# A change to a kernel

A Trainium2 kernel in Tile. Each change is traced through the code before it is run; then its result is given, and at the end why.

## The inputs

The reference program's inputs, by name, type and shape:

~~~text
x: float32 [4, 512, 128, 64]
L0_conv_ln_attn_g: float32 [8192]
L0_conv_ln_attn_b: float32 [8192]
L0_conv_ln_freq_g: float32 [8192]
L0_conv_ln_freq_b: float32 [8192]
L0_conv_ln_time_g: float32 [8192]
L0_conv_ln_time_b: float32 [8192]
L0_conv_Wk: float32 [8192, 64]
L0_conv_Wv: float32 [8192, 64]
L0_conv_Wr: float32 [8192, 64]
L0_conv_Wo: float32 [64, 8192]
L0_conv_w_decay: float32 [64]
L0_conv_freq_W: float32 [64, 64, 3]
L0_conv_freq_b: float32 [64]
L0_conv_time_W: float32 [8192, 1, 3]
L0_conv_time_b: float32 [8192]
L0_conv_time_ln_g: float32 [8192]
L0_conv_time_ln_b: float32 [8192]
L0_conv_ffn_W1: float32 [64, 256]
L0_conv_ffn_b1: float32 [256]
L0_conv_ffn_W2: float32 [256, 64]
L0_conv_ffn_b2: float32 [64]
L1_conv_w_real: float32 [64, 128, 128]
L1_conv_w_imag: float32 [64, 128, 128]
~~~

## The kernel

This version passes the check below.

~~~python
from contextlib import ExitStack
import numpy as np
import concourse.bass as bass
import concourse.tile as tile
from concourse import mybir
from concourse.masks import make_identity
from concourse._compat import with_exitstack
F32 = mybir.dt.float32
AF = mybir.ActivationFunctionType
ALU = mybir.AluOpType
PSUM = bass.MemoryType.PSUM
DRAM = bass.MemoryType.DRAM
P = 128
T = 512
NF = 128
H = 64
D = NF * H
NCH = D // P
SL = 512
NS = D // SL
NPR = NCH // 2
NT = T // P
S = 64
FF = 4 * H
M = 128
KMA = 25
HALO = KMA // 2
TURN = 16
MODES = np.concatenate([np.arange(0, M, 4), np.arange(2, M, 4), np.arange(1, M, 2)])
IMAG = np.roll(MODES, H)
HALVES = np.arange(D).reshape(-1, 2, 2, 2, H)
HALVES[:, 1] = HALVES[:, 1, :, ::-1].copy()
HALVES = HALVES.reshape(D)
EPS = 1e-5
G1, B1, G2, B2, G3, B3, TB, G4, B4, W0, W1, W2 = range(12)
@with_exitstack
def conv_seq_kernel(
    ctx: ExitStack,
    tc: tile.TileContext,
    x: bass.AP,
    xt: bass.AP,
    vecs: bass.AP,
    wkvr: bass.AP,
    wo: bass.AP,
    wdec: bass.AP,
    wconv: bass.AP,
    fbias: bass.AP,
    w1: bass.AP,
    fb1: bass.AP,
    w2: bass.AP,
    fb2: bass.AP,
    wri: bass.AP,
    dftv: bass.AP,
    dftd: bass.AP,
    dfte: bass.AP,
    idfte: bass.AP,
    idfto: bass.AP,
    avg: bass.AP,
    avgh: bass.AP,
    out: bass.AP,
):
    B = x.shape[0]
    dram = ctx.enter_context(tc.tile_pool(name="dram", bufs=1, space=DRAM))
    x4 = [dram.tile([T, D], F32, tag=f"x4_{b}", name=f"x4_{b}") for b in range(B)]
    layer0(tc, dram, x, xt, vecs, wkvr, wo, wdec, wconv, fbias, w1, fb1, w2, fb2, x4)
    layer1(tc, x4, wri, dftv, dftd, dfte, idfte, idfto, avg, avgh, out)
@with_exitstack
def layer0(ctx, tc, dram, x, xt, vecs, wkvr, wo, wdec, wconv, fbias, w1, fb1, w2, fb2, x4):
    nc = tc.nc
    B = x.shape[0]
    x2d = [dram.tile([NCH, P, T], F32, tag=f"x2_{b}", name=f"x2_{b}") for b in range(B)]
    tod = [dram.tile([NCH, P, T], F32, tag=f"to_{b}", name=f"to_{b}") for b in range(B)]
    cgd = dram.tile([NCH, 2, P], F32, tag="cgd", name="cgd")
    decay = ctx.enter_context(tc.tile_pool(name="decay", bufs=1))
    fr = ctx.enter_context(tc.tile_pool(name="fr", bufs=3))
    const = ctx.enter_context(tc.tile_pool(name="const", bufs=1))
    bk = ctx.enter_context(tc.tile_pool(name="bk", bufs=2))
    rowp = ctx.enter_context(tc.tile_pool(name="rowp", bufs=1))
    tiny = ctx.enter_context(tc.tile_pool(name="tiny", bufs=2))
    ps_a = ctx.enter_context(tc.tile_pool(name="ps_a", bufs=1, space=PSUM))
    ps_c = ctx.enter_context(tc.tile_pool(name="ps_c", bufs=1, space=PSUM))
    ps_s = ctx.enter_context(tc.tile_pool(name="ps_s", bufs=1, space=PSUM))
    ps_m = ctx.enter_context(tc.tile_pool(name="ps_m", bufs=1, space=PSUM))
    ps_p = ctx.enter_context(tc.tile_pool(name="ps_p", bufs=1, space=PSUM))
    def two(pool, tag):
        return pool.tile([P, 2, SL], F32, tag=tag, name=tag)
    ident = const.tile([P, P], F32, name="ident")
    make_identity(nc, ident)
    mhalf = const.tile([P, NT], F32, name="mhalf")
    nc.gpsimd.memset(mhalf, -0.5)
    ones = const.tile([P, 32], F32, name="ones")
    nc.gpsimd.memset(ones, 1.0)
    pick = const.tile([P, 2], F32, name="pick")
    nc.gpsimd.memset(pick, 0.0)
    for q in range(4):
        nc.gpsimd.memset(pick[32 * q : 32 * q + 1, q % 2 : q % 2 + 1], 1.0 / D)
    onesd = const.tile([P, 1], F32, name="onesd")
    nc.gpsimd.memset(onesd, 1.0 / D)
    def load(name, src):
        t = const.tile(list(src.shape), F32, name=name)
        nc.scalar.dma_start(t, src)
        return t
    vec = load("vec", vecs)
    wc_sb = load("wc_sb", wconv)
    dec = load("dec", wdec)
    fb_sb = load("fb_sb", fbias)
    w1_sb = load("w1_sb", w1)
    fb1_sb = load("fb1_sb", fb1)
    w2_sb = load("w2_sb", w2)
    fb2_sb = load("fb2_sb", fb2)
    sel = const.tile([P, 2, 2, S], F32, name="sel")
    for k in range(2):
        for i in range(2):
            nc.vector.tensor_copy(sel[:, k, i, :], ident[:, k * S : (k + 1) * S])
    nc.scalar.activation(dec, dec, AF.Exp)
    nc.scalar.activation(dec, dec, AF.Exp, scale=-1.0)
    decb = decay.tile([P, T], F32, name="decb")
    nc.vector.tensor_copy(decb, dec.to_broadcast([P, T]))
    cgs = [const.tile([P, P], F32, name=f"cg{k}") for k in range(3)]
    for cg in cgs:
        nc.gpsimd.memset(cg, 0.0)
    at_one = const.tile([P, 2], F32, name="at_one")
    nc.vector.tensor_reduce(at_one[:, 0:1], ident.rearrange("p (q k) -> p q k", k=32)[:, :, 1], mybir.AxisListType.X, ALU.add)
    nc.vector.tensor_scalar(at_one[:, 1:2], at_one[:, 0:1], -1.0, 1.0, ALU.mult, ALU.add)
    tb_all = vec[:, TB, :]
    fix = vec[:, G3 : B3 + 1, :].rearrange("p k c -> p c k")
    AHEAD = 14
    halves = [slice(0, H), slice(H, P)]
    def neighbours(q, c):
        return (c - 1, q), (c + 1, 1 - q)
    def rows_of(q, d):
        return 1 - q if d < 0 else q
    def prepare():
        both = rowp.tile([P, SL], F32, tag="rg", name="both")[:, 0:P].rearrange("p (k c) -> p k c", k=2)
        pcs = two(ps_c, "c"), two(ps_m, "m")
        for k, v in ((0, G2), (1, B2)):
            for r in range(2):
                for q in range(2):
                    j = r if q == 0 else 1 - r
                    o, src = pcs[r][:, k, 0:NCH], vec[:, v, :]
                    at = slice(2 * q + j, NCH, 4)
                    nc.tensor.matmul(
                        o[:, at], lhsT=wc_sb[:, q, 0:P], rhs=src[:, at], start=q == 0, stop=True,
                        skip_group_check=True,
                    )
                for q in range(2):
                    j = r if q == 0 else 1 - r
                    for d, n in neighbours(q, 0):
                        first, last = 2 * q + j, 2 * q + j + NCH - 4
                        first, last = first + 4 * (first + d < 0), last - 4 * (last + d >= NCH)
                        qn = (first + d) // 2 % 2
                        rs = halves[rows_of(qn, d)]
                        nc.tensor.matmul(
                            pcs[r][halves[n], k, first : last + 1 : 4], lhsT=wc_sb[rs, qn, P:],
                            rhs=vec[rs, v, first + d : last + d + 1 : 4], start=False, stop=True,
                            skip_group_check=True,
                        )
        for r in range(2):
            for q in range(2):
                at = slice(2 * q + (r if q == 0 else 1 - r), NCH, 4)
                nc.vector.tensor_scalar_mul(both[:, 0, at], pcs[r][:, 0, at], -1.0)
                nc.vector.tensor_scalar(both[:, 1, at], pcs[r][:, 1, at], fb_sb, None, ALU.add)
        pg = two(ps_c, "c")
        nc.tensor.transpose(pg[:, 0, 0:P], both.rearrange("p k c -> p (k c)"), ident)
        cgt = rowp.tile([P, SL], F32, tag="state", name="cgt")[:, 0:P]
        nc.vector.tensor_copy(cgt, pg[:, 0, 0:P])
        for k in range(2):
            nc.scalar.dma_start(cgd[:, k, :], cgt[k * NCH : (k + 1) * NCH, :])
        t012 = rowp.tile([P, SL], F32, tag="rg", name="t012")[:, 0 : 3 * NCH].rearrange("p (k c) -> p k c", k=3)
        t0, t1, t2 = t012[:, 0, :], t012[:, 1, :], t012[:, 2, :]
        nc.vector.tensor_tensor(t0, vec[:, W0, :], vec[:, B3, :], ALU.mult)
        nc.vector.tensor_tensor(t1, vec[:, W1, :], vec[:, B3, :], ALU.mult)
        nc.vector.tensor_tensor(t1, t1, t0, ALU.add)
        nc.vector.tensor_tensor(t2, vec[:, W2, :], vec[:, B3, :], ALU.mult)
        nc.vector.tensor_tensor(t2, t2, t1, ALU.add)
        nc.vector.tensor_tensor(tb_all, vec[:, TB, :], t2, ALU.add)
        for k in (W0, W1, W2):
            nc.vector.tensor_tensor(vec[:, k, :], vec[:, k, :], vec[:, G3, :], ALU.mult)
        nc.vector.tensor_scalar_mul(fix[:, :, 0], t1, -1.0)
        nc.vector.tensor_scalar_mul(fix[:, :, 1], t0, -1.0)
    sums = {}
    def rsqrt(rs, var):
        nc.gpsimd.tensor_scalar(rs, var, EPS, None, ALU.add)
        nc.gpsimd.tensor_tensor(rs, rs, mhalf, ALU.pow)
    def cols(name):
        return tiny.tile([P, NT], F32, tag=name, name=name)
    def spread(ps, col):
        for t in range(NT):
            nc.tensor.matmul(
                ps[:, t * P : (t + 1) * P], lhsT=col[:, t : t + 1].to_broadcast([P, P]), rhs=ident,
                start=True, stop=True,
            )
    def add_up(st, i, pair, squares, first, last):
        for j in range(2):
            for k, src in ((0, pair), (1, squares)):
                q = 2 * j + k
                nc.tensor.matmul(
                    st[32 * q : 32 * q + 32, :], lhsT=ones, rhs=src[:, j, :],
                    start=first, stop=last,
                )
    def finish(st, bank, tag):
        s_sb = rowp.tile([P, SL], F32, tag="s", name="s_sb")
        nc.scalar.copy(s_sb, st)
        yield CHAIN
        pm = bank()
        for t in range(NT):
            nc.tensor.matmul(
                pm[:, 2 * t : 2 * t + 2], lhsT=s_sb[:, t * P : (t + 1) * P], rhs=pick,
                start=True, stop=True,
            )
        me = tiny.tile([P, NT, 2], F32, tag=f"me{tag}", name="me")
        nc.vector.tensor_copy(me.rearrange("p t k -> p (t k)"), pm[:, 0 : 2 * NT])
        return me[:, :, 0], me[:, :, 1]
    def moments(mean, square, tag):
        var, rs, mrs = cols(f"var{tag}"), cols(f"rs{tag}"), cols(f"mrs{tag}")
        nc.vector.tensor_tensor(var, mean, mean, ALU.mult)
        nc.vector.tensor_tensor(var, square, var, ALU.subtract)
        rsqrt(rs, var)
        nc.vector.tensor_tensor(mrs, mean, rs, ALU.mult)
        return rs, mrs
    def rows(bank, a, b, names):
        both = rowp.tile([P, 2, SL], F32, tag=names, name=names)
        for k, col in enumerate((a, b)):
            pb = bank()
            spread(pb, col)
            nc.scalar.copy(both[:, k, :], pb)
            yield CHAIN
        return both[:, 0, :], both[:, 1, :]
    def pair_of(row):
        return row.unsqueeze(1).to_broadcast([P, 2, SL])
    def load_x(b, i):
        xp = fr.tile([P, 2, SL], F32, tag="xp", name="xp")
        nc.sync.dma_start(xp, xt[b, 2 * i : 2 * i + 2].rearrange("c p t -> p c t"))
        return xp
    def spare(tag, n):
        return fr.tile([P, 2, n], F32, tag=tag, name=tag, bufs={"z": 4, "wx": 2}.get(tag, 3))
    def c_bank():
        return two(ps_c, "c")
    def of_a():
        return two(ps_a, "a")[:, 0, :]
    def of_p():
        return ps_p.tile([P, SL], F32, tag="p", name="p")
    projected = {}
    scanned = {}
    carried = {}
    causal = {}
    scale = {}
    opened = {}
    ahead = {}
    begin = {}
    free_s = [True]
    feeding = [False]
    held = [False]
    narrowly = set()
    unscanned = [True]
    def project(b):
        pa = two(ps_m, "m") if b == 1 else two(ps_a, "a")
        held[0] = b == 1
        if b == 0:
            psum_w = ps_p.tile([P, SL], F32, tag="p", name="psum_w")
        stt = rowp.tile([P, NT, NS, 6], F32, tag="stt", name="stt")
        def token_major(i, xk):
            s, h = i // 2, i % 2 * 2
            nc.sync.dma_start(
                xk, x[b, h * P : (h + 2) * P, s * SL : (s + 1) * SL].rearrange("(t p) d -> p t d", p=P)
            )
            return xk
        def statistics(i, xk):
            s, h = i // 2, i % 2 * 2
            for t in range(2):
                stats = nc.vector.bn_stats(stt[:, h + t, s, :], xk[:, t, :])
                if b > 1:
                    tc.keep_in_program_order(stats)
        def weights(i):
            if i < NPR:
                w = spare("wx", 4 * S + SL).rearrange("p k n -> p (k n)")[:, 0 : 16 * S]
                w = w.rearrange("p (c s) -> p c s", c=4)
                nc.sync.dma_start(w, wkvr[2 * i : 2 * i + 4, :, 0 : 4 * S].rearrange("c p s -> p c s"))
                for k in range(2):
                    ws[i + k] = w[:, 2 * k : 2 * k + 2, :]
        def scale_weights(i, wq, pinned=False):
            for j in range(2):
                w = wq[:, j, 0 : 3 * S]
                scaled = nc.vector.tensor_scalar_mul(w, w, vec[:, G1, 2 * i + j : 2 * i + j + 1])
                if pinned:
                    tc.keep_in_program_order(scaled)
        ws, xps, xks = {}, {}, {}
        if b > 1:
            weights(0)
            scale_weights(0, ws[0])
            xps[0] = load_x(b, 0)
        for i in range(NPR):
            first, last = i == 0, i == NPR - 1
            if b > 1:
                xks[i] = token_major(i, two(bk, "sq" if i % 2 else "x2"))
                if i % 2 == 0:
                    weights(i + 2)
                if not last:
                    xps[i + 1] = load_x(b, i + 1)
                wq, xp = ws.pop(i), xps.pop(i)
                for k in (i - 2, NPR - 2, NPR - 1) if last else (i - 2,):
                    if k in xks:
                        statistics(k, xks.pop(k))
            else:
                if unscanned[0]:
                    wq, xk = two(fr, "x1")[:, :, 0 : 4 * S + 3], spare("z", SL)
                else:
                    both = spare("wx", 4 * S + SL)
                    wq, xk = both[:, :, 0 : 4 * S], both[:, :, 4 * S :]
                n = 4 * S + 2 * (b == 0)
                nc.sync.dma_start(wq[:, :, 0 : n], wkvr[2 * i : 2 * i + 2, :, 0 : n].rearrange("c p s -> p c s"))
                xp = load_x(b, i)
                token_major(i, xk)
            if b == 0:
                nc.gpsimd.memset(wq[:, :, n:], 1.0)
                for j in range(2):
                    c = 2 * i + j
                    w = wq[:, j, :]
                    nc.tensor.matmul(
                        psum_w[0 : S + 2, 0 : 4 * S + 3], lhsT=w[:, 3 * S : 4 * S + 2], rhs=w,
                        start=c == 0, stop=c == NCH - 1,
                    )
            if b < 2:
                scale_weights(i, wq)
                statistics(i, xk)
            elif not last:
                scale_weights(i + 1, ws[i + 1], True)
            for j in range(2):
                for k in range(2):
                    nc.tensor.matmul(
                        pa[:, k, :], lhsT=wq[:, j, k * P : (k + 1) * P], rhs=xp[:, j, :],
                        start=first and j == 0, stop=last and j == 1,
                    )
                yield 1.0
        kvrg = rowp.tile([P, 2, SL], F32, tag="kvrg", name="kvrg")
        nc.scalar.copy(kvrg, pa)
        held[0] = False
        projected[b] = (kvrg, stt, psum_w) if b == 0 else (kvrg, stt)
    def scan(b):
        kvrg, stt, *left = projected.pop(b)
        bank = of_p if b == 1 else of_a
        rs, sq = cols("rs1"), cols("sq1")
        mean = cols("mean1")
        var = cols("var1")
        mv = tiny.tile([P, NT, 2], F32, tag="mv", name="mv")
        for t in range(NT):
            nc.vector.bn_aggr(mv[:, t, :], stt[:, t, :, :])
        nc.vector.tensor_copy(mean, mv[:, :, 0])
        nc.vector.tensor_tensor(sq, mean, mean, ALU.mult)
        nc.vector.tensor_tensor(sq, sq, mv[:, :, 1], ALU.add)
        nc.vector.tensor_copy(var, mv[:, :, 1])
        rsqrt(rs, var)
        if b == 0:
            psum_w, = left
            w_sb = rowp.tile([P, SL], F32, tag="rg", name="w_sb")
            nc.vector.tensor_copy(w_sb[0 : S + 2, 0 : 4 * S + 3], psum_w[0 : S + 2, 0 : 4 * S + 3])
            twice = rowp.tile([P, SL], F32, tag="state", name="twice")
            t4 = twice[S : S + 2, 0 : 6 * S].rearrange("p (q i s) -> p q i s", i=2, s=S)
            for i in range(2):
                nc.vector.tensor_copy(t4[:, :, i, :], w_sb[S : S + 2, 0 : 3 * S].rearrange("p (q s) -> p q s", s=S))
            pw = bank()
            for q in range(3):
                nc.tensor.matmul(
                    pw[:, 2 * q : 2 * q + 2], lhsT=twice[S : S + 2, 2 * S * q : 2 * S * (q + 1)],
                    rhs=ident[S : S + 2, S : S + 2], start=True, stop=True,
                )
            pq = pw[:, P : P + S + 3]
            nc.tensor.matmul(
                pq, lhsT=sel[0:S, 0, :, :].rearrange("p i s -> p (i s)"), rhs=w_sb[0:S, 3 * S : 4 * S + 3],
                start=True, stop=True,
            )
            gw = sums["gw"] = const.tile([P, 3], F32, name="gw")
            bw = sums["bw"] = const.tile([P, 3], F32, name="bw")
            pw3 = pw[:, 0:6].rearrange("p (q k) -> p q k", k=2)
            nc.vector.tensor_scalar_mul(gw, pw3[:, :, 0], -1.0)
            nc.vector.tensor_copy(bw, pw3[:, :, 1])
            qo = sums["qo"] = const.tile([P, S + 1], F32, name="qo")
            nc.vector.tensor_copy(qo[S:P, 0:S], pq[S:P, 0:S])
            nc.vector.tensor_scalar_mul(qo[S:P, S:], pq[S:P, S + 2 :], 1.0 / D)
        gw, bw, qo = sums["gw"], sums["bw"], sums["qo"]
        rb, mb = yield from rows(bank, rs, mean, "rm" if b > 1 else "rm3")
        if b == 0:
            kv = two(fr, "x1")
        else:
            kv = spare("wx", 4 * S + SL)[:, :, 0:SL]
        for k in range(2):
            pk = bank()
            nc.tensor.matmul(
                pk, lhsT=sel[:, k, :, :].rearrange("p i s -> p (i s)"), rhs=kvrg[:, 0, :],
                start=True, stop=True,
            )
            nc.vector.scalar_tensor_tensor(kv[:, k, :], mb, gw[:, k : k + 1], pk, ALU.mult, ALU.add)
            nc.vector.tensor_tensor(kv[:, k, :], kv[:, k, :], rb, ALU.mult)
            yield CHAIN
        pr = bank()
        nc.tensor.matmul(
            pr, lhsT=sel[0:S, 0, :, :].rearrange("p i s -> p (i s)"), rhs=kvrg[0:S, 1, :],
            start=True, stop=True,
        )
        rg = rowp.tile([P, SL], F32, tag="rg", name="rg")
        nc.vector.scalar_tensor_tensor(rg, mb, gw[:, 2:3], pr, ALU.mult, ALU.add)
        nc.vector.tensor_tensor(rg, rg, rb, ALU.mult)
        nc.scalar.activation(rg, rg, AF.Sigmoid, bias=bw[:, 2:3])
        nc.vector.tensor_scalar(kv[:, 1, :], kv[:, 1, :], bw[:, 1:2], None, ALU.add)
        nc.vector.scalar_tensor_tensor(kv[:, 0, :], kv[:, 0, :], bw[:, 0:1], kv[:, 1, :], ALU.add, ALU.mult)
        state = rowp.tile([P, SL], F32, tag="state", name="state")
        nc.vector.tensor_tensor_scan(state, decb, kv[:, 0, :], 0.0, ALU.mult, ALU.add)
        rst = rowp.tile([P, SL], F32, tag="rst", name="rst", bufs=2)
        nc.vector.tensor_tensor(rst, rg, state, ALU.mult)
        yield CHAIN
        pq = bank()
        nc.tensor.matmul(pq[S:P, :], lhsT=qo[S:P, 0:S], rhs=rst[S:P, :], start=True, stop=True)
        hs = rowp.tile([P, SL], F32, tag="rg", name="hs")
        nc.vector.scalar_tensor_tensor(hs[S:P, :], kvrg[S:P, 1, :], 2.0, pq[S:P, :], ALU.mult, ALU.add)
        nc.vector.tensor_tensor(hs[S:P, :], hs[S:P, :], rst[S:P, :], ALU.mult)
        yield CHAIN
        pe = bank()
        for t in range(NT):
            tt = slice(t * P, (t + 1) * P)
            nc.tensor.matmul(pe[:, t : t + 1], lhsT=rst[S:P, tt], rhs=qo[S:P, S:], start=True, stop=True)
            nc.tensor.matmul(pe[:, NT + t : NT + t + 1], lhsT=hs[S:P, tt], rhs=onesd[S:P, :], start=True, stop=True)
        mean2 = cols("mean2")
        nc.vector.tensor_tensor(mean2, pe[:, 0:NT], mean, ALU.add)
        nc.vector.tensor_tensor(sq, pe[:, NT : 2 * NT], sq, ALU.add)
        rs, mrs = moments(mean2, sq, 2)
        scanned[b] = rst, rs, mrs
        unscanned[0] = False
        yield CHAIN
    def attend_and_convolve(b):
        rst, rs, mrs = scanned.pop(b)
        rb, mb = yield from rows(of_a, rs, mrs, "rm4" if b == 1 else "rm")
        nc.vector.tensor_scalar(mb, mb, at_one[:, 1:2], at_one[:, 0:1], ALU.mult, ALU.add)
        x1s, zs, ws, cvs, waiting = {}, {}, {}, {}, {}
        def attend(i):
            xp = load_x(b, i)
            wo_sb = fr.tile([P, P], F32, tag="wo", name="wo_sb")
            nc.sync.dma_start(wo_sb, wo[:, i, :])
            at = two(ps_a, "a")
            for j in range(2):
                for hs in halves:
                    nc.tensor.matmul(
                        at[hs, j, :], lhsT=wo_sb[halves[j], hs], rhs=rst[halves[j], :], start=True, stop=True
                    )
            x1 = x1s[i] = fr.tile([P, 2, SL], F32, tag="x1", name="x1")
            nc.vector.tensor_tensor(x1, at, xp, ALU.add)
            z = fr.tile([P, 2, SL], F32, tag="z", name="z", bufs=4)
            for j in range(2):
                zs[2 * i + j] = z[:, j, :]
            nc.vector.tensor_tensor(z, x1, pair_of(rb), ALU.mult)
        def scaled(i):
            for j in range(2):
                at = H * (j ^ i % 2)
                nc.sync.dma_start(cgs[i % 3][at : at + 2, :], cgd[2 * i + j])
            wcs = fr.tile([P, 2, P + H], F32, tag="wcs", name="wcs")
            for j in range(2):
                c = 2 * i + j
                ws[c] = wcs[:, j, :]
                nc.scalar.mul(wcs[:, j, :], wc_sb[:, i % 2, :], vec[:, G2, c : c + 1])
        def around(i):
            cv = cvs[i] = c_bank() if i % 2 or held[0] else two(ps_m, "m")
            for j in range(2):
                rs = halves[j ^ i % 2]
                for hs in halves:
                    nc.tensor.matmul(
                        cv[hs, j, :], lhsT=cgs[i % 3][rs, hs], rhs=mb[rs, :], start=True, stop=False
                    )
            for j in range(2):
                c = 2 * i + j
                for n, h in neighbours(i % 2, c):
                    if 0 <= n < NCH:
                        rs = halves[rows_of(n // 2 % 2, n - c)]
                        nc.tensor.matmul(
                            cv[halves[h], j, :], lhsT=ws[n][rs, P:], rhs=zs[n][rs, :], start=False, stop=False
                        )
        def convolve(i):
            cv = cvs.pop(i)
            for j in range(2):
                c = 2 * i + j
                nc.tensor.matmul(cv[:, j, :], lhsT=ws[c][:, 0:P], rhs=zs[c], start=False, stop=True)
            nc.scalar.activation(cv, cv, AF.Gelu_apprx_tanh)
            if b and i % 3 == 2:
                both = bk.tile([P, NT, SL], F32, tag="ob", name="both")
                x2, sq2 = both[:, 0:2, :], both[:, 2:4, :]
            else:
                x2, sq2 = two(bk, "x2"), two(bk, "sq")
            nc.vector.tensor_tensor(x2, cv, x1s.pop(i), ALU.add)
            nc.gpsimd.dma_start(x2d[b][2 * i : 2 * i + 2].rearrange("c p t -> p c t"), x2)
            nc.scalar.activation(sq2, x2, AF.Square)
            for c in (2 * i - 2, 2 * i - 1):
                zs.pop(c, None)
                ws.pop(c, None)
            if i + 2 < NPR:
                scaled(i + 2)
            waiting[i] = x2, sq2
        late = 4 if b else 3
        for i in range(NPR + late):
            while begin[attend_and_convolve] < b + (min(i, 3) - 3) / 4:
                yield BLOCKED
            while i == 3 and feeding[0]:
                yield BLOCKED
            if i == 3:
                st = ps_s.tile([P, SL], F32, tag="s", name="st")
                free_s[0] = False
            if i < 2:
                scaled(i)
            if i < NPR:
                attend(i)
            if 1 < i < NPR + 2:
                around(i - 2)
            if b and i > 3:
                yield 7.0
            if i >= late:
                add_up(st, i - late, *waiting.pop(i - late), i == late, i == NPR + late - 1)
            if 1 < i < NPR + 2:
                convolve(i - 2)
            if not b or i <= 3:
                yield 7.0
            if b == 0 and i >= NPR and i < NPR + 2:
                begin[attend_and_convolve] = b + (0.25 if i == NPR else 0.75)
        begin[attend_and_convolve], free_s[0] = b + 1, True
        mean3, sq3 = yield from finish(st, of_a, 3)
        carried[b] = moments(mean3, sq3, 3)
    def fetch(tag, src, b, i):
        t = bk.tile([P, 2, SL], F32, tag=tag, name=tag, bufs=3 if tag == "kx" else 2)
        nc.sync.dma_start(t, src[b][2 * i : 2 * i + 2].rearrange("c p t -> p c t"))
        return t
    def normed(b, i, x2, xr, rb, mb, pinned=False):
        nc.sync.dma_start(x2, x2d[b][2 * i : 2 * i + 2].rearrange("c p t -> p c t"))
        first = nc.vector.tensor_tensor(xr, x2, pair_of(rb), ALU.mult)
        if pinned:
            tc.keep_in_program_order(first)
        nc.vector.tensor_tensor(xr, xr, pair_of(mb), ALU.subtract)
    def tapped(b, i, xr, to, pinned=False):
        for j in range(2):
            c = slice(2 * i + j, 2 * i + j + 1)
            nc.scalar.activation(
                to[:, j, :], xr[:, j, :], AF.Identity, bias=tb_all[:, c], scale=vec[:, W2, c]
            )
            for k, w in ((1, W1), (2, W0)):
                tap = nc.vector.scalar_tensor_tensor(
                    to[:, j, k:], xr[:, j, : SL - k], vec[:, w, c], to[:, j, k:], ALU.mult, ALU.add
                )
                if pinned and j == 0 and k == 1:
                    tc.keep_in_program_order(tap)
        cc = slice(2 * i, 2 * i + 2)
        nc.gpsimd.tensor_tensor(to[:, :, 0:2], to[:, :, 0:2], fix[:, cc, :], ALU.add)
        nc.gpsimd.dma_start(tod[b][cc].rearrange("c p t -> p c t"), to)
    def convolve_ahead(b, bank):
        rb, mb = yield from rows(bank, *carried[b], "rm3")
        ahead[b] = rb, mb
        for i in range(AHEAD):
            xr = spare("x1", SL)
            normed(b, i, xr, xr, rb, mb, True)
            yield
            tapped(b, i, xr, spare("z", SL), True)
            yield
    def convolve_time(b):
        bank = of_a if b == B - 1 else of_p
        made = AHEAD if b in ahead else 0
        moment = carried.pop(b)
        if made:
            rb, mb = ahead.pop(b)
        else:
            rb, mb = yield from rows(bank, *moment, "rm" if b == B - 1 else "rm3")
        st = bank()
        waiting, added = [], 0
        n = NPR - made
        for k in range(n + 2):
            while waiting and waiting[0][0] == k - 2:
                add_up(st, 0, *waiting.pop(0)[1:], added == 0, added == NPR - 1)
                added += 1
            if k < n:
                if b == B - 1:
                    x2, xr, to, sq = spare("xp", SL), spare("x1", SL), spare("z", SL), two(bk, "sq")
                else:
                    x2 = bk.tile([P, 2, SL], F32, tag="kx", name="x2", bufs=3)
                    xr, to = two(bk, "kd"), bk.tile([P, 2, SL], F32, tag="k3", name="to", bufs=3)
                    sq = bk.tile([P, 2, SL], F32, tag="sq4", name="sq4", bufs=2)
                normed(b, made + k, x2, xr, rb, mb, made > 0 and k < 4)
                tapped(b, made + k, xr, to)
                nc.scalar.activation(sq, to, AF.Square)
                waiting.append((k, to, sq))
                i = k * made // n
                if i != (k + 1) * made // n:
                    to = fetch("kh", tod, b, i)
                    sq = bk.tile([P, 2, SL], F32, tag="mid", name="sq5", bufs=4)
                    nc.scalar.activation(sq, to, AF.Square)
                    waiting.append((k, to, sq))
            yield 7.0 * (NPR + 2) / (n + 2)
        mean, sq = yield from finish(st, bank, 4)
        causal[b] = moments(mean, sq, 4)
    def residual(b, i):
        rb, mb = scale[b]
        x2 = fetch("kx", x2d, b, i)
        to = fetch("kh", tod, b, i)
        d = two(bk, "kd")
        nc.vector.tensor_tensor(d, to, pair_of(rb), ALU.mult)
        nc.vector.tensor_tensor(d, d, pair_of(mb), ALU.subtract)
        return x2, d
    def add_residual(b, i, x2, d):
        x3 = spare("z", SL) if b == B - 1 and i < 2 else bk.tile([P, 2, SL], F32, tag="k3", name="x3", bufs=3)
        for j in range(2):
            c = slice(2 * i + j, 2 * i + j + 1)
            tc.keep_in_program_order(nc.scalar.activation(
                d[:, j, :], d[:, j, :], AF.Identity, bias=vec[:, B4, c], scale=vec[:, G4, c]
            ))
        nc.vector.tensor_tensor(x3, d, x2, ALU.add)
        return x3
    def open_feed(b):
        last = b == B - 1
        scale[b] = yield from rows(of_a if last else of_p, *causal.pop(b), "rm3" if last else "rm4")
        opened[b] = {}
        for i in range(2):
            opened[b][i] = add_residual(b, i, *residual(b, i))
            yield CHAIN
    def feed_forward(b):
        x3s = opened.pop(b)
        mids, x4s, obs, sums2 = {}, {}, {}, {}
        lag = 1 if b + 2 < B else 2
        turn = [0]
        while not free_s[0]:
            yield BLOCKED
        feeding[0] = True
        def unit():
            turn[0] ^= 1
            return two(ps_m, "m") if turn[0] else c_bank()
        def widen(i, q):
            x3 = x3s[i]
            pm = unit()
            for h in range(2):
                for j in range(2):
                    nc.tensor.matmul(
                        pm[halves[j], h, :], lhsT=w1_sb[halves[h], q * H : (q + 1) * H], rhs=x3[halves[h], j, :],
                        start=True, stop=True,
                    )
            mid = mids[i, q] = bk.tile([P, 2, SL], F32, tag="mid", name="mid", bufs=4)
            nc.scalar.activation(mid, pm, AF.Gelu_apprx_tanh, bias=fb1_sb[:, q : q + 1])
        def narrow(i, q):
            if q == 0:
                sums2[i] = of_p(), ps_s.tile([P, SL], F32, tag="s", name="pb")
            mid = mids.pop((i, q))
            for h in range(2):
                for j in range(2):
                    nc.tensor.matmul(
                        sums2[i][j][halves[h], :], lhsT=w2_sb[halves[j], q, :], rhs=mid[halves[j], h, :],
                        start=q == 0, stop=q == 3,
                    )
            if q < 3:
                return
            x3 = x3s.pop(i)
            if lag > 1:
                pair = spare("wx", 4 * S + SL)[:, :, 0:SL]
                x4s[i] = [pair[:, j, :] for j in range(2)]
            else:
                x4s[i] = [bk.tile([P, SL], F32, tag="x4t", name="x4t", bufs=3) for _ in range(2)]
            for j, pa in enumerate(sums2.pop(i)):
                nc.vector.scalar_tensor_tensor(x4s[i][j], pa, fb2_sb, x3[:, j, :], ALU.add, ALU.add)
        def store(i):
            pt = unit()
            for j, x4t in enumerate(x4s.pop(i)):
                for t in range(NT):
                    nc.tensor.transpose(pt[:, j, t * P : (t + 1) * P], x4t[:, t * P : (t + 1) * P], ident)
            s = i // 2
            if i % 2 == 0:
                obs[s] = bk.tile([P, NT, SL], F32, tag="ob", name="ob")
            o = obs[s][:, :, i % 2 * 2 * P : (i % 2 + 1) * 2 * P].rearrange("p t (j w) -> p j t w", j=2)
            pt = pt.rearrange("p j (t w) -> p j t w", t=NT)
            if i % 2:
                for h in range(2):
                    nc.scalar.copy(o[:, :, :, halves[1 - h]], pt[:, :, :, halves[h]])
                nc.gpsimd.dma_start(
                    x4[b][:, s * SL : (s + 1) * SL].rearrange("(t p) d -> p t d", p=P), obs.pop(s)
                )
            else:
                nc.scalar.copy(o, pt)
        early = None
        done = 0.0
        quarter = 2.25 * (NPR + 1) / (NPR + lag)
        widen(0, 0)
        widen(0, 1)
        for i in range(NPR + lag):
            if i >= lag:
                store(i - lag)
            for q in range(4):
                done += quarter
                if i < NPR:
                    if q < 2:
                        widen(i, q + 2)
                    elif i + 1 < NPR:
                        widen(i + 1, q - 2)
                    if i + 2 < NPR and q == 1:
                        coming = residual(b, i + 2)
                    if i + 2 < NPR and q == 3:
                        x3s[i + 2] = add_residual(b, i + 2, *coming)
                    narrow(i, q)
                if q == 3 and b + 2 < B and i > 1:
                    early = early or convolve_ahead(b + 1, lambda: unit()[:, 0, :])
                    next(early, None)
                if q == 3 or narrowly:
                    yield done
                    done = 0.0
        feeding[0] = False
    CHAIN = 6.0
    BLOCKED = -1.0
    def run(b, stages):
        for stage, share in stages:
            for weight in stage(b):
                if weight == CHAIN or stage is attend_and_convolve:
                    narrowly.add((stage, b))
                elif weight != BLOCKED:
                    narrowly.discard((stage, b))
                yield BLOCKED if weight == BLOCKED else weight * share / whole[stage]
            narrowly.discard((stage, b))
    def in_turn(leads, *pairs):
        at, running = [0.0, 0.0], [None, None]
        def step(k):
            n = int(at[k])
            b, *stages = pairs[n][k]
            if running[k] is None:
                first = stages[0][0]
                if first in needed and b not in needed[first]:
                    return False
                running[k] = run(b, stages)
            share = next(running[k], None)
            if share == BLOCKED:
                return False
            if share is None:
                running[k] = None
                at[k] = n + 1.0
            else:
                at[k] = min(at[k] + share, n + 0.999)
            return True
        while min(at) < len(pairs):
            n = int(at[0])
            lead = leads[n] + (leads[n + 1] - leads[n]) * (at[0] - n) if n < len(pairs) else 0.0
            k = 1 if at[1] < at[0] + lead else 0
            if at[k] >= len(pairs) or not step(k):
                step(1 - k)
    def nothing(b):
        yield 1.0
    J, Z, A, C, O, F = project, scan, attend_and_convolve, convolve_time, open_feed, feed_forward
    begin[A] = 0
    needed = {A: scanned, C: carried, O: causal, F: opened}
    whole = {
        J: 2.0 * NPR, Z: 7 * CHAIN, A: 7.0 * NPR + 3 * CHAIN, C: 7.0 * (NPR + 2) + 3 * CHAIN, O: 4 * CHAIN,
        F: 9.0 * (NPR + 1), nothing: 1.0,
    }
    with tc.manual_schedule(engines={nc.tensor.engine}):
        for _ in project(0):
            pass
        prepare()
        in_turn(
            (0.12, 0.12, 0.08, 0.1, 0.08, 0.1, -0.05, 0.08, 0.0),
            ((0, (Z, 0.12), (A, 0.88)), (1, (J, 0.88), (Z, 0.12))),
            ((0, (C, 1.0)), (1, (A, 1.0))),
            ((0, (O, 0.05), (F, 0.95)), (2, (J, 0.88), (Z, 0.12))),
            ((1, (C, 1.0)), (2, (A, 1.0))),
            ((1, (O, 0.05), (F, 0.95)), (3, (J, 0.88), (Z, 0.12))),
            ((2, (C, 1.0)), (3, (A, 1.0))),
            ((2, (O, 0.05), (F, 0.95)), (3, (C, 0.95), (O, 0.05))),
            ((3, (F, 1.0)), (3, (nothing, 1.0))),
        )
@with_exitstack
def layer1(ctx, tc, x4, wri, dftv, dftd, dfte, idfte, idfto, avg, avgh, out):
    nc = tc.nc
    B = len(x4)
    CG = 4
    G = 2
    dft = ctx.enter_context(tc.tile_pool(name="dft", bufs=1))
    io = ctx.enter_context(tc.tile_pool(name="io", bufs=2))
    const = ctx.enter_context(tc.tile_pool(name="const1", bufs=1))
    spec = ctx.enter_context(tc.tile_pool(name="spec", bufs=1))
    ps = ctx.enter_context(tc.tile_pool(name="ps", bufs=4, space=PSUM))
    def load(pool, eng, name, src):
        t = pool.tile(list(src.shape), F32, name=name)
        eng.dma_start(t, src)
        return t
    dftv_sb = load(dft, nc.sync, "dftv_sb", dftv)
    dftd_sb = load(dft, nc.sync, "dftd_sb", dftd)
    dfte_sb = load(dft, nc.sync, "dfte_sb", dfte)
    idfte_sb = load(const, nc.scalar, "idfte_sb", idfte)
    idfto_sb = load(const, nc.scalar, "idfto_sb", idfto)
    avg_sb = load(const, nc.scalar, "avg_sb", avg)
    avgh_sb = load(const, nc.scalar, "avgh_sb", avgh)
    def bank(tag):
        return ps.tile([P, SL], F32, tag=tag, name=tag)
    def by_c(row):
        return row.rearrange("p (a c l) -> p a l c", c=H, l=2)
    def by_n(row):
        return row.rearrange("p (a l c) -> p a l c", c=H, l=2)
    def evacuate(i, dst, src):
        if i % 2:
            nc.scalar.copy(dst, src)
        else:
            nc.vector.tensor_copy(dst, src)
    def slab(b, s):
        xin = io.tile([P, NT, SL], F32, tag="big", name="xin", bufs=5)
        nc.sync.dma_start(
            xin, x4[b][:, s * SL : (s + 1) * SL].rearrange("(c p) d -> p c d", p=P)
        )
        return xin
    def shifted_slab(b, s):
        xin = io.tile([P, NT, SL], F32, tag="big", name="xin", bufs=5)
        c = slice(s * SL, (s + 1) * SL)
        nc.sync.dma_start(xin[TURN:P, 0, :], x4[b][0 : P - TURN, c])
        nc.sync.dma_start(xin[0:TURN, 0, :], x4[b][T - TURN : T, c])
        nc.sync.dma_start(xin[:, 1:NT, :], x4[b][P - TURN : T - TURN, c].rearrange("(c p) d -> p c d", p=P))
        return xin
    def transform(b, xf):
        for g in range(NS // 2):
            edge = io.tile([P, SL], F32, tag="edge", name="edge")
            uv, ev, pf = [], [], []
            for k in range(2):
                s = 2 * g + k
                c = slice(s * SL, (s + 1) * SL)
                xin = shifted_slab(b, s)
                ends = xin[0 : 2 * TURN, 0, :]
                if k == 0:
                    first = ends
                for q in (32,) if k == 0 else (H, H + 32):
                    nc.scalar.copy(edge[q : q + 2 * TURN, :], ends)
                u = io.tile([P, 2, SL], F32, tag="uv0", name="u")
                v = io.tile([P, 2, SL], F32, tag="uv1", name="v")
                nc.vector.tensor_tensor(v, xin[:, 0:2, :], xin[:, 2:4, :], ALU.subtract)
                nc.vector.tensor_tensor(u, xin[:, 0:2, :], xin[:, 2:4, :], ALU.add)
                t = io.tile([P, 2, SL], F32, tag="ev", name="ev")
                for i, op in enumerate((ALU.add, ALU.subtract)):
                    nc.vector.tensor_tensor(t[:, i, :], u[:, 0, :], u[:, 1, :], op)
                uv.append(v)
                ev.append(t)
                pf.append([bank("ab"[g % 2]), bank("ab"[g % 2])])
            for k in range(2):
                for i in range(2):
                    for r in range(2):
                        h = 1 - r
                        nc.tensor.matmul(
                            pf[k][r][h * H : (h + 1) * H, :], lhsT=dftd_sb[:, i, r, :], rhs=uv[k][:, i, :],
                            start=(i == 0), stop=False,
                        )
            for k in range(2):
                for i in range(2):
                    for r in range(2):
                        q = r * H + i * H // 2
                        nc.tensor.matmul(
                            pf[k][r][q : q + H // 2, :], lhsT=dftv_sb[:, i, r, :], rhs=ev[k][:, i, :],
                            start=True, stop=False,
                        )
            for k in range(2):
                for r in range(2):
                    at = slice(k * H + 32 * r, k * H + 32 * r + 2 * TURN)
                    for h in range(2):
                        hs = slice(h * H, (h + 1) * H)
                        nc.tensor.matmul(
                            pf[k][r][hs, :], lhsT=dfte_sb[at, hs], rhs=edge[at, :] if k + r else first,
                            start=False, stop=True,
                        )
            for k in range(2):
                s = 2 * g + k
                for r in range(2):
                    nc.scalar.copy(by_c(xf[:, r, s * SL : (s + 1) * SL]), by_n(pf[k][r]))
    def mix(xf):
        xc = xf.rearrange("p b r (a c l) -> p b r a c l", c=H, l=2)
        for g in range(H // CG):
            w = io.tile([P, CG, 2, 2, M], F32, tag="big", name="w", bufs=5)
            nc.sync.dma_start(w, wri[:, g * CG : (g + 1) * CG, :, :, :])
            w4 = w[:, :, 1, 0, :].rearrange("p c (n i m) -> p c n i m", n=2, i=2)[:, :, :, 0, :]
            for t in (w4, w[:, :, 1, 1, 0:H]):
                nc.gpsimd.tensor_scalar(t, t, -1.0, 0.0, ALU.mult, ALU.add)
            for q in range(CG // 2):
                c0 = g * CG + 2 * q
                py = [bank("b"), bank("b")]
                for r in range(2):
                    for j in range(2):
                        o = py[r][:, j * G * NF : (j + 1) * G * NF]
                        nc.tensor.matmul(
                            o, lhsT=w[:, 2 * q + j, 0, r, :], rhs=xc[:, :, 0, :, c0 + j, :], start=True,
                            stop=False,
                        )
                        nc.tensor.matmul(
                            o, lhsT=w[:, 2 * q + j, 1, r, :], rhs=xc[:, :, 1, :, c0 + j, :],
                            start=False, stop=True,
                        )
                for r in range(2):
                    for b in range(G):
                        evacuate(
                            b,
                            xc[:, b, r, :, c0 : c0 + 2, :],
                            py[r].rearrange("p (c b a l) -> p b a c l", c=2, b=G, l=2)[:, b],
                        )
    def invert(b, xf):
        halves = {}
        def waves(s):
            c = slice(s * SL, (s + 1) * SL)
            ev, od = [bank("a"), bank("a")], [bank("a"), bank("a")]
            for h in range(2):
                hs = slice(h * H, (h + 1) * H)
                nc.tensor.matmul(ev[h], lhsT=idfte_sb[hs, :], rhs=xf[hs, 0, c], start=True, stop=True)
            for i in range(2):
                nc.tensor.matmul(od[i], lhsT=idfto_sb[:, i, :], rhs=xf[:, 1, c], start=True, stop=True)
            even = io.tile([P, 2, SL], F32, tag="ev", name="even")
            two = io.tile([P, SL], F32, tag="even", name="two")
            nc.scalar.copy(two, ev[1])
            halves[s] = []
            for i, op in enumerate((ALU.add, ALU.subtract)):
                nc.vector.tensor_tensor(even[:, i, :], ev[0], two, op)
            for i in range(2):
                pm = io.tile([P, 2, SL], F32, tag=f"uv{i}", name="pm")
                for k, op in enumerate((ALU.add, ALU.subtract)):
                    nc.vector.tensor_tensor(pm[:, k, :], even[:, i, :], od[i], op)
                halves[s].append(pm)
        def trends(s):
            c = slice(s * SL, (s + 1) * SL)
            xin = slab(b, s)
            halo = io.tile([P, SL], F32, tag="edge", name="halo")
            for j in range(NT):
                at = 32 * j
                if j > 0:
                    nc.sync.dma_start(halo[at : at + HALO, :], x4[b][j * P - HALO : j * P, c])
                    at += HALO
                if j + 1 < NT:
                    nc.sync.dma_start(halo[at : at + HALO, :], x4[b][(j + 1) * P : (j + 1) * P + HALO, c])
            po = [bank("b") for _ in range(NT)]
            for j in range(NT):
                nc.tensor.matmul(po[j], lhsT=avg_sb[:, j, :], rhs=xin[:, j, :], start=True, stop=False)
            for j in range(NT):
                at = slice(32 * j, 32 * j + (HALO if j in (0, NT - 1) else 2 * HALO))
                nc.tensor.matmul(po[j], lhsT=avgh_sb[at, :], rhs=halo[at, :], start=False, stop=True)
            pm = halves.pop(s)
            for j in range(NT):
                nc.vector.tensor_tensor(by_n(xin[:, j, :]), by_n(po[j]), by_c(pm[j % 2][:, j // 2, :]), ALU.add)
            nc.gpsimd.dma_start(out[b, :, c].rearrange("(c p) d -> p c d", p=P), xin)
        for s in range(NS + 1):
            if s < NS:
                waves(s)
            if s > 0:
                trends(s - 1)
    with tc.manual_schedule(engines={nc.tensor.engine}):
        for b0 in range(0, B, G):
            xf = spec.tile([P, G, 2, D], F32, tag="xf", name="xf")
            for b in range(G):
                transform(b0 + b, xf[:, b, :, :])
            mix(xf)
            for b in range(G):
                invert(b0 + b, xf[:, b, :, :])
def _constants():
    a = np.zeros((T, T))
    for t in range(T):
        for s in range(t - HALO, t + KMA - HALO):
            a[t, min(max(s, 0), T - 1)] += 1.0 / KMA
    around = np.zeros((T, T))
    for t in range(T):
        for s in range(t - HALO, t + KMA - HALO):
            around[t, s % T] += 1.0 / KMA
    k, n = MODES, np.arange(T)
    angle = 2.0 * np.pi * ((k[:, None] * n[None, :]) % T) / T
    waves = np.stack([np.cos(angle), -np.sin(angle)])
    dft = waves @ (np.eye(T) - around)
    at = np.concatenate([np.arange(T - TURN, T), np.arange(TURN)])
    edge = (waves @ (around - a))[:, :, at]
    dfte = np.stack([edge[0].T, np.roll(edge[1], H, axis=0).T])
    dft = np.roll(dft, TURN, axis=2)
    weight = np.where(k == 0, 1.0, 2.0)[:, None] / T
    idft = waves * weight
    idft[1, k == 0] = 0.0
    q = H // 2
    idfte = np.concatenate([idft[r, i : i + q, :P] for i in (0, q) for r in range(2)])
    idfto = np.concatenate([idft[r, H:, : T // 2] for r in range(2)])
    tiles = [slice(i * P, (i + 1) * P) for i in range(NT)]
    avg = np.stack([a[s, s].T for s in tiles], axis=1)
    avgh = np.zeros((NT, 32, P))
    for j, s in enumerate(tiles):
        at = [t for t in range(s.start - HALO, s.start) if t >= 0]
        at += [t for t in range(s.stop, s.stop + HALO) if t < T]
        avgh[j, : len(at)] = a[s][:, at].T
    c = {
        "dftv": dft[:, :H, :P].reshape(2, 2, H // 2, P).transpose(3, 1, 0, 2),
        "dftd": dft[:, H:, : T // 2].reshape(2, H, 2, P).transpose(3, 2, 0, 1),
        "dfte": np.concatenate([dfte.reshape(2 * 32, M)] * 2),
        "idfte": idfte,
        "idfto": idfto.reshape(M, 2, P),
        "avg": avg,
        "avgh": avgh.reshape(P, P),
    }
    return {n: v.astype(np.float32) for n, v in c.items()}
def _inputs(x, i):
    def cols(v):
        return v[HALVES].reshape(NCH, P).T
    time_w = i["time_W"].reshape(D, 3)
    vecs = [i[n] for n in ("ln_attn_g", "ln_attn_b", "ln_freq_g", "ln_freq_b", "ln_time_g")]
    vecs += [i[n] for n in ("ln_time_b", "time_b", "time_ln_g", "time_ln_b")]
    vecs += [time_w[:, k] for k in range(3)]
    wkvr = [i["Wk"], i["Wv"], i["Wr"], i["Wo"].T, i["ln_attn_g"][:, None], i["ln_attn_b"][:, None]]
    wo = i["Wo"][:, HALVES].reshape(S, NPR, 2, P).transpose(2, 0, 1, 3)
    taps = i["freq_W"].transpose(2, 1, 0)
    wconv = np.zeros((P, 2, 3 * H), np.float32)
    for q in range(2):
        for a in range(2):
            sa = slice((a ^ q) * H, (a ^ q) * H + H)
            for b in range(2):
                wconv[sa, q, (b ^ q) * H : (b ^ q) * H + H] = taps[a - b + 1]
            wconv[sa, q, 2 * H :] = taps[2 - 2 * a]
    planes = []
    for rows, parts in ((MODES, ("w_real", "w_imag")), (IMAG, ("w_imag", "w_real"))):
        w = [i[n][:, rows][..., MODES] for n in parts]
        planes += [[v[..., q : q + H // 2] for q in (0, H // 2) for v in w], [v[..., H:] for v in w]]
    wri = np.stack([np.concatenate(p, axis=2) for p in planes], axis=2)
    b = x.shape[0]
    a = {
        "x": x.reshape(b, T, D),
        "xt": x.reshape(b, T, D).transpose(0, 2, 1)[:, HALVES].reshape(b, NCH, P, T),
        "vecs": np.stack([cols(v) for v in vecs], axis=1),
        "wkvr": np.concatenate(wkvr, axis=1)[HALVES].reshape(NCH, P, 4 * S + 2),
        "wo": wo.reshape(P, NPR, P),
        "wdec": np.concatenate([i["w_decay"]] * 2)[:, None],
        "wconv": wconv,
        "fbias": np.concatenate([i["freq_b"]] * 2)[:, None],
        "w1": np.concatenate([i["ffn_W1"]] * 2, axis=0),
        "fb1": np.concatenate([i["ffn_b1"].reshape(4, H).T] * 2),
        "w2": np.concatenate([i["ffn_W2"].reshape(4, H, H).transpose(1, 0, 2)] * 2),
        "fb2": np.concatenate([i["ffn_b2"]] * 2)[:, None],
        "wri": wri.reshape(H, M, 2, 2, M).transpose(1, 0, 2, 3, 4),
        **_constants(),
    }
    return {n: np.ascontiguousarray(v) for n, v in a.items()}
def kernel(**inputs):
    import concourse.bacc as _bacc
    from concourse.bass_utils import run_bass_kernel_spmd as _run
    given = {n.split("_conv_", 1)[-1]: np.asarray(v) for n, v in inputs.items()}
    x = given.pop("x")
    arrays = _inputs(x, given)
    nc = _bacc.Bacc("TRN2", target_bir_lowering=False, num_devices=1)
    args = [nc.dram_tensor(f"in_{n}", v.shape, F32, kind="ExternalInput").ap() for n, v in arrays.items()]
    args.append(nc.dram_tensor("out_0", (x.shape[0], T, D), F32, kind="ExternalOutput").ap())
    with tile.TileContext(nc) as tc:
        conv_seq_kernel(tc, *args)
    r = _run(nc, [{f"in_{n}": v for n, v in arrays.items()}], core_ids=[0])
    return r.results[0]["out_0"].reshape(x.shape)
~~~

## The check

Each version is built for the chip and then run in the instruction-level simulator with its race detector on. The run must end, and the outputs must be finite and agree with the reference within bounds. A version can fail by a data race, a semaphore race, a deadlock, NaN or inf, wrong values, a read of memory that it has not written, or a refusal by the build. The simulator fills memory that was never written with NaN and refuses most reads of bytes that still belong to an earlier tile. Tile gives a tile its slot at its first write; tiles of one tag take their slots in the order in which the code first writes them, while other ready work may be reordered; a deadlock over slots is found when the kernel is built. The race detector takes semaphore waits and drains, with what follows from them, as order. Queue order serves between TensorE's matmuls and transposes, except in the row-tile case below; on another engine it does not order a compute instruction's write after an earlier compute instruction's read, whatever the distance. It also counts as data races, when nothing orders them, two engines on one PSUM bank and 32-partition quadrant, reads included; two matmuls from different row tiles of one tiling mode into one bank and quadrant; and two Pool instructions in which different Q7 cores both read or both write the same 16 partitions, the cores being counted from each operand's start partition. A wait on an engine's compute instruction covers its earlier compute instructions. Most reads of SBUF or PSUM bytes last written under another tensor's name are refused, padding included.

## Change 1, to the kernel above

~~~diff
--- before.py
+++ after.py
@@ -745,7 +745,7 @@
         J: 2.0 * NPR, Z: 7 * CHAIN, A: 7.0 * NPR + 3 * CHAIN, C: 7.0 * (NPR + 2) + 3 * CHAIN, O: 4 * CHAIN,
         F: 9.0 * (NPR + 1), nothing: 1.0,
     }
-    with tc.manual_schedule(engines={nc.tensor.engine}):
+    with tc.manual_schedule(engines={nc.tensor.engine, nc.vector.engine}):
         for _ in project(0):
             pass
         prepare()
~~~

### Trace

1. The diff has one hunk. It alters the engine set of `tc.manual_schedule` around layer 0, from `{nc.tensor.engine}` to `{nc.tensor.engine, nc.vector.engine}`. No tile, shape, bank, index or operand changes. It affects every VectorE instruction traced by `project(0)`, `prepare()` and the `in_turn` stages: their issue order becomes the order of tracing. Layer 1's own `manual_schedule` is unchanged.

2. What the old order allowed. Only chosen VectorE instructions were pinned, through `tc.keep_in_program_order`, for example `if b > 1: tc.keep_in_program_order(stats)`. For b = 0 and b = 1 the `bn_stats` were left free, so a `bn_stats` waiting for a slot could be passed by later VectorE work. After the change it cannot be passed. In that pinned order, whatever stands first on VectorE holds up all that follows.

3. The question is therefore whether the traced order ever puts a VectorE first write of a tile ahead of a VectorE last read of the tile that holds its slot. Pools with `bufs=1` come first: `rowp` has `stt`, `kvrg`, `rg`, `state`, `s`, `rm`, `rm3` and `rm4`.

4. Tag `stt`. `project(b)` does `stt = rowp.tile([P, NT, NS, 6], F32, tag="stt", name="stt")` in a pool with `bufs=1`, so there is one slot. Its first write is `nc.vector.bn_stats(stt[:, h + t, s, :], xk[:, t, :])`. Its last reads are in `scan(b)`: `nc.vector.bn_aggr(mv[:, t, :], stt[:, t, :, :])`. `project(0)` runs to its end before `in_turn`, and `prepare()` does not touch `stt`. On entry to `in_turn` the slot is held by stt(0), whose readers have not yet been traced.

5. `in_turn`, first trips by hand. `at = [0.0, 0.0]`, n = 0, lead = leads[0] + (0.12 − 0.12)·0 = 0.12. The test `k = 1 if at[1] < at[0] + lead else 0` compares 0.0 < 0.12, so k = 1. `pairs[0][1]` is `(1, (J, 0.88), (Z, 0.12))`; J is not in `needed`, so `run(1, ...)` starts `project(1)`.
In its i = 0 trip, `if b < 2:` calls `scale_weights(i, wq)` and `statistics(i, xk)`, ahead of the first `yield 1.0`. That traces `bn_stats` into stt(1).

6. Middle trips. `yield 1.0` is inside the `for j` loop, so each J step adds 0.88/64 = 0.01375. Lane 1 stays chosen until at[1] ≥ 0.12, which takes 9 steps (0.12375). Those cover i = 0 to 4, each with its two `bn_stats`, ten in all. Only then is k = 0 and `scan(0)` started, with its four `bn_aggr` on stt(0).

7. Could `needed` or BLOCKED bring `scan(0)` forward? `needed` lists A, C, O and F only, and `project` yields no BLOCKED. Step 5's order therefore stands.

8. VectorE's fixed order is then: `bn_stats` stt(1) at i = 0, more of J(1), and finally `bn_aggr` stt(0). The first `bn_stats` needs the slot, the slot is freed only after `bn_aggr` on stt(0), and that stands behind it on the same pinned engine. This is a cycle. In the former version `bn_aggr` could go first, since J(1)'s `bn_stats` were unpinned and the matmuls of J(1) need only `wq` and `xp`, not `stt`.

9. Other places, briefly. For later b the order is harmless: J(2) follows Z(1) in lane 1, and J(3) follows Z(2), so `stt` is already read. Tag `x1` in attend holds at most three tiles: at trip i, x1(i−2), x1(i−1) and x1(i), with `convolve(i-2)` releasing one. `convolve_ahead` makes its last `tapped` call at i = 31 of `feed_forward`, when lane 1 has only finished the rows of A(2); no fourth `x1` tile arises.
`mid` has up to three live of four, `x4t` two of three, and the `wx` tiles two of two. These fit in traced order.

10. A redundant `keep_in_program_order` on an already pinned engine is not defined in the printed lines; nothing is assumed about it. Data races gain nothing from fixing an order.

11. Weighing: the cycle over the single `stt` slot is fixed by the traced order on every schedule and arises before any output, during scheduling of layer 0. The forecast is a deadlock over slots, reported when the kernel is built.

Verdict before the run: it deadlocks (chance of passing: 4 in 100).

### Result

The version deadlocked.

~~~text
DeadlockException: Deadlock detected!
Tile wcs_1161 (needed by I-1162, InstActivation from kernel.py::458) is waiting for a slot of tag 'wcs' (without tag= or offset=, a tile's tag is its name) of pool 'fr' (bufs=3); all of that tag's slots are held by wcs_1017, wcs_1048, wcs_1108.
Tile wx_1035 (needed by I-1036, InstDMACopy from kernel.py::311) is waiting for a slot of tag 'wx' (without tag= or offset=, a tile's tag is its name) of pool 'fr' (bufs=2); all of that tag's slots are held by wx_1003, wx_984.
Tile wo_sb_1127 (needed by I-1128, InstDMACopy from kernel.py::437) is waiting for a slot of tag 'wo' of pool 'fr' (bufs=3); all of that tag's slots are held by wo_sb_1022, wo_sb_1053, wo_sb_1079.
Tile z_817 (needed by I-821, InstDMACopy from kernel.py::264) is waiting for a slot of tag 'z' (without tag= or offset=, a tile's tag is its name) of pool 'fr' (bufs=4); all of that tag's slots are held by z_761, z_775, z_789, z_803.
Tile stt_759 (needed by I-768, InstBNStats from kernel.py::271) is waiting for a slot of tag 'stt' (without tag= or offset=, a tile's tag is its name) of pool 'rowp' (bufs=1); all of that tag's slots are held by stt_158.
Tile x1_816 (needed by I-818, InstDMACopy from kernel.py::311) is waiting for a slot of tag 'x1' (without tag= or offset=, a tile's tag is its name) of pool 'fr' (bufs=3); all of that tag's slots are held by x1_774, x1_788, x1_802.
Tile xp_819 (needed by I-820, InstDMACopy from kernel.py::233) is waiting for a slot of tag 'xp' (without tag= or offset=, a tile's tag is its name) of pool 'fr' (bufs=3); all of that tag's slots are held by xp_777, xp_791, xp_805.
If the tiles on a line above must be live at the same time, raise bufs= for their tag or give some of them another tag.
  line 1034, in kernel: with tile.TileContext(nc) as tc:
~~~

## Trying a fix

Steps 4 to 8 found this fault. The message's `stt_759`, needed by the `InstBNStats` I-768, is stt(1); `stt_158`, holding the one `rowp` slot, is stt(0). One repair is two `stt` slots, since both tiles are live in the traced order; `in_turn` can then stay.

~~~diff
--- before.py
+++ after.py
@@ -259,5 +259,5 @@
         if b == 0:
             psum_w = ps_p.tile([P, SL], F32, tag="p", name="psum_w")
-        stt = rowp.tile([P, NT, NS, 6], F32, tag="stt", name="stt")
+        stt = rowp.tile([P, NT, NS, 6], F32, tag="stt", name="stt", bufs=2)
         def token_major(i, xk):
             s, h = i // 2, i % 2 * 2
~~~

With two slots, J(1)'s `bn_stats` no longer wait for the `bn_aggr` behind them; stt(2) comes after Z(0) and Z(1). The added slot costs 4·16·6·4 = 1536 bytes per partition, on about 201 KiB by a hand count, against roughly 208 usable. The other tags seem to fit their slots in traced order. The main risk is a second overlap between the two lanes that the first deadlock hid; it looks small. Chance of passing: 85 in 100.

The patched version passed the check.

The pass confirms that a second `stt` slot ends the slot cycle and that no other deadlock lay behind it. VectorE stays pinned, so nothing of the change is given up; the price is 1536 bytes per partition. The patch cures the fault and adds no order. That the hand count of space is exact is not shown, only that the tiles fit; the patched version was not run on a chip.

## Why change 1 failed

The rule is the check's statement that a tile gets its slot at its first write, joined to the fixed order the code asks for: on a pinned engine, the last read of the tile that holds the slot may not be traced after the write that waits for it. Before the change neither the `bn_stats` of J(1) nor the `bn_aggr` of Z(0) was pinned, so the waiting `bn_stats` could be passed by `bn_aggr`.

On a chip. The build stops while the instructions are being ordered, so no program exists and nothing reaches a chip.

The trace in hindsight. The forecast was right, and by the true cause: steps 4 to 8 name the slot and the `bn_stats` that the message prints, and the `bn_aggr` that it does not print. Recounted, step 6 holds: 0.88/64 = 0.01375, nine steps give 0.12375, trips 0 to 4 carry ten `bn_stats`.

Step 9 has a false detail, "only finished the rows of A(2)". Two quarters before the end of trip 31, lane 0 stands at 2.05 + 0.95·126/132 = 2.9568, and the lead is 0.0991. Lane 1, at 3.0496 after two CHAINs, is below 3.0560, so `attend(0)` of A(2) is traced there, ahead of the last `tapped` call. Its finding of no fourth `x1` tile is unhurt.

The patched version settles step 10's doubt and the later slot orders: VectorE stays pinned there and it builds.

To carry over. When an engine is added to `tc.manual_schedule`, check every tag against its number of slots: the last uses on that engine of the tile that must give up its slot have to be traced before the new tile's first write on it, or before any instruction on it that depends on that write where another engine makes it. Interleaved stages are followed in their real tracing order. Where this does not hold, the tag needs another slot or one of its tiles another tag, those uses an earlier place, the waiting instructions a later one, or one side must stay unpinned.
